# Carry of segment sums between tiles, and zeroing of the tail of the segment-sum arrays in DRAM

A Trainium2 kernel in raw Bass, reviewed for correctness before it was run.

## The reference

~~~python
import numpy as np
import jax
import jax.numpy as jnp
def _softmax(x, axis=-1):
    return jax.nn.softmax(x, axis=axis)
def _gelu(x):
    return jax.nn.gelu(x, approximate=True)
def _silu(x):
    return jax.nn.silu(x)
def _sigmoid(x):
    return jax.nn.sigmoid(x)
def _layernorm(x, axis=-1, eps=1e-05):
    m = jnp.mean(x, axis=axis, keepdims=True)
    v = jnp.var(x, axis=axis, keepdims=True)
    return (x - m) / jnp.sqrt(v + eps)
def _scatter_add(tgt, idx, src, axis=0):
    return tgt.at[idx].add(src)
def _segment_sum(src, seg, n):
    return jax.ops.segment_sum(src, seg, n)
kernel_name = 'mk_gnn_resnorm_d2_gnn_r8_67eeed'
def setup_inputs(seed: int=0):
    np.random.seed(seed)
    _w = jnp.asarray
    def _rec_inputs():
        import jax
        import jax.numpy as jnp
        _gk = jax.random.key(seed)
        x = -0.0009044 + 1 * jax.random.normal(jax.random.fold_in(_gk, 1), (12500, 16), jnp.float32)
        _s = jax.random.randint(jax.random.fold_in(_gk, 2), (200000,), 0, 12500, jnp.int32)
        _d = jax.random.randint(jax.random.fold_in(_gk, 3), (200000,), 0, 12500, jnp.int32)
        _loop = jnp.arange(12500, dtype=jnp.int32)
        src = jnp.concatenate([_s, _d, _loop])
        dst = jnp.concatenate([_d, _s, _loop])
        _o = jnp.argsort(dst, stable=True)
        src = src[_o]
        dst = dst[_o]
        edge_attr_8 = -0.00019784 + 0.999804 * jax.random.normal(jax.random.fold_in(_gk, 12), (412500, 8), jnp.float32)
        edge_weight = jax.random.uniform(jax.random.fold_in(_gk, 14), (412500,), jnp.float32, 0.0, 1)
        return (x, src, dst, edge_attr_8, edge_weight)
    x, src, dst, edge_attr_8, edge_weight = _rec_inputs()
    def _L0_gnn_setup():
        import jax, jax.numpy as jnp
        import numpy as np
        N_NODES = 12500
        N_EDGES = 400000
        F_IN = 16
        F_HID = 32
        def _gcn_conv(x, row, col, edge_w, W, b, num_nodes):
            loop = jnp.arange(num_nodes)
            r = jnp.concatenate([row, loop])
            c = jnp.concatenate([col, loop])
            ew = jnp.concatenate([edge_w, jnp.ones((num_nodes,), dtype=edge_w.dtype)])
            deg = jax.ops.segment_sum(ew, c, num_segments=num_nodes)
            dis = jnp.where(deg > 0, jax.lax.rsqrt(deg), 0.0)
            norm = dis[r] * ew * dis[c]
            xw = x @ W.T
            msg = xw[r] * norm[:, None]
            out = jax.ops.segment_sum(msg, c, num_segments=num_nodes)
            return out + b
        key = jax.random.key(seed)
        ks = jax.random.split(key, 8)
        x = jax.random.normal(ks[0], (N_NODES, F_IN), dtype=jnp.float32)
        edge_index = jax.random.randint(ks[1], (2, N_EDGES), 0, N_NODES, dtype=jnp.int64)
        edge_w = jax.random.uniform(ks[2], (N_EDGES,), dtype=jnp.float32)
        W1 = jax.random.normal(ks[3], (F_HID, F_IN), dtype=jnp.float32) * 0.1
        b1 = jax.random.normal(ks[4], (F_HID,), dtype=jnp.float32) * 0.1
        W2 = jax.random.normal(ks[5], (F_IN, F_HID), dtype=jnp.float32) * 0.1
        b2 = jax.random.normal(ks[6], (F_IN,), dtype=jnp.float32) * 0.1
        return {'x': x, 'edge_index': edge_index, 'edge_w': edge_w, 'W1': W1, 'b1': b1, 'W2': W2, 'b2': b2, 'num_nodes': N_NODES}
    _L0_gnn_all = _L0_gnn_setup()
    _L0_gnn_in = {k: v for k, v in _L0_gnn_all.items() if k in ('W1', 'b1', 'W2', 'b2')}
    del _L0_gnn_all
    def _L1_gnn_setup():
        import jax, jax.numpy as jnp
        import numpy as np
        N = 6250
        E = 100000
        S = 2
        D_NODE_IN, D_EDGE_IN, D, H, D_OUT = (16, 8, 64, 64, 16)
        LN_EPS = 1e-05
        def _mlp(x, w0, b0, w1, b1):
            return jax.nn.silu(x @ w0 + b0) @ w1 + b1
        def _ln(x, g, b):
            m = jnp.mean(x, axis=-1, keepdims=True)
            v = jnp.var(x, axis=-1, keepdims=True)
            return (x - m) * jax.lax.rsqrt(v + LN_EPS) * g + b
        key = jax.random.key(seed)
        ks = iter(jax.random.split(key, 40))
        p = lambda shape: jax.random.normal(next(ks), shape, dtype=jnp.float32) * 0.1
        inp = {'node_feat': jax.random.normal(next(ks), (N, D_NODE_IN), dtype=jnp.float32), 'edge_feat': jax.random.normal(next(ks), (E, D_EDGE_IN), dtype=jnp.float32), 'senders': jax.random.randint(next(ks), (E,), 0, N, dtype=jnp.int32), 'receivers': jax.random.randint(next(ks), (E,), 0, N, dtype=jnp.int32), 'node_enc_w0': p((D_NODE_IN, H)), 'node_enc_b0': p((H,)), 'node_enc_w1': p((H, D)), 'node_enc_b1': p((D,)), 'node_enc_g': jnp.ones((D,), jnp.float32), 'node_enc_beta': jnp.zeros((D,), jnp.float32), 'edge_enc_w0': p((D_EDGE_IN, H)), 'edge_enc_b0': p((H,)), 'edge_enc_w1': p((H, D)), 'edge_enc_b1': p((D,)), 'edge_enc_g': jnp.ones((D,), jnp.float32), 'edge_enc_beta': jnp.zeros((D,), jnp.float32), 'edge_blk_w0': p((S, 3 * D, H)), 'edge_blk_b0': p((S, H)), 'edge_blk_w1': p((S, H, D)), 'edge_blk_b1': p((S, D)), 'edge_blk_g': jnp.ones((S, D), jnp.float32), 'edge_blk_beta': jnp.zeros((S, D), jnp.float32), 'node_blk_w0': p((S, 2 * D, H)), 'node_blk_b0': p((S, H)), 'node_blk_w1': p((S, H, D)), 'node_blk_b1': p((S, D)), 'node_blk_g': jnp.ones((S, D), jnp.float32), 'node_blk_beta': jnp.zeros((S, D), jnp.float32), 'dec_w0': p((D, H)), 'dec_b0': p((H,)), 'dec_w1': p((H, D_OUT)), 'dec_b1': p((D_OUT,))}
        return inp
    _L1_gnn_all = _L1_gnn_setup()
    _L1_gnn_in = {k: v for k, v in _L1_gnn_all.items() if k in ('node_enc_w0', 'node_enc_b0', 'node_enc_w1', 'node_enc_b1', 'node_enc_g', 'node_enc_beta', 'edge_enc_w0', 'edge_enc_b0', 'edge_enc_w1', 'edge_enc_b1', 'edge_enc_g', 'edge_enc_beta', 'edge_blk_w0', 'edge_blk_b0', 'edge_blk_w1', 'edge_blk_b1', 'edge_blk_g', 'edge_blk_beta', 'node_blk_w0', 'node_blk_b0', 'node_blk_w1', 'node_blk_b1', 'node_blk_g', 'node_blk_beta', 'dec_w0', 'dec_b0', 'dec_w1', 'dec_b1')}
    del _L1_gnn_all
    return {'x': x, 'src': src, 'dst': dst, 'edge_attr_8': edge_attr_8, 'edge_weight': edge_weight, 'L0_gnn_W1': _L0_gnn_in['W1'], 'L0_gnn_b1': _L0_gnn_in['b1'], 'L0_gnn_W2': _L0_gnn_in['W2'], 'L0_gnn_b2': _L0_gnn_in['b2'], 'L1_gnn_node_enc_w0': _L1_gnn_in['node_enc_w0'], 'L1_gnn_node_enc_b0': _L1_gnn_in['node_enc_b0'], 'L1_gnn_node_enc_w1': _L1_gnn_in['node_enc_w1'], 'L1_gnn_node_enc_b1': _L1_gnn_in['node_enc_b1'], 'L1_gnn_node_enc_g': _L1_gnn_in['node_enc_g'], 'L1_gnn_node_enc_beta': _L1_gnn_in['node_enc_beta'], 'L1_gnn_edge_enc_w0': _L1_gnn_in['edge_enc_w0'], 'L1_gnn_edge_enc_b0': _L1_gnn_in['edge_enc_b0'], 'L1_gnn_edge_enc_w1': _L1_gnn_in['edge_enc_w1'], 'L1_gnn_edge_enc_b1': _L1_gnn_in['edge_enc_b1'], 'L1_gnn_edge_enc_g': _L1_gnn_in['edge_enc_g'], 'L1_gnn_edge_enc_beta': _L1_gnn_in['edge_enc_beta'], 'L1_gnn_edge_blk_w0': _L1_gnn_in['edge_blk_w0'], 'L1_gnn_edge_blk_b0': _L1_gnn_in['edge_blk_b0'], 'L1_gnn_edge_blk_w1': _L1_gnn_in['edge_blk_w1'], 'L1_gnn_edge_blk_b1': _L1_gnn_in['edge_blk_b1'], 'L1_gnn_edge_blk_g': _L1_gnn_in['edge_blk_g'], 'L1_gnn_edge_blk_beta': _L1_gnn_in['edge_blk_beta'], 'L1_gnn_node_blk_w0': _L1_gnn_in['node_blk_w0'], 'L1_gnn_node_blk_b0': _L1_gnn_in['node_blk_b0'], 'L1_gnn_node_blk_w1': _L1_gnn_in['node_blk_w1'], 'L1_gnn_node_blk_b1': _L1_gnn_in['node_blk_b1'], 'L1_gnn_node_blk_g': _L1_gnn_in['node_blk_g'], 'L1_gnn_node_blk_beta': _L1_gnn_in['node_blk_beta'], 'L1_gnn_dec_w0': _L1_gnn_in['dec_w0'], 'L1_gnn_dec_b0': _L1_gnn_in['dec_b0'], 'L1_gnn_dec_w1': _L1_gnn_in['dec_w1'], 'L1_gnn_dec_b1': _L1_gnn_in['dec_b1']}
def reference(x, src, dst, edge_attr_8, edge_weight, L0_gnn_W1, L0_gnn_b1, L0_gnn_W2, L0_gnn_b2, L1_gnn_node_enc_w0, L1_gnn_node_enc_b0, L1_gnn_node_enc_w1, L1_gnn_node_enc_b1, L1_gnn_node_enc_g, L1_gnn_node_enc_beta, L1_gnn_edge_enc_w0, L1_gnn_edge_enc_b0, L1_gnn_edge_enc_w1, L1_gnn_edge_enc_b1, L1_gnn_edge_enc_g, L1_gnn_edge_enc_beta, L1_gnn_edge_blk_w0, L1_gnn_edge_blk_b0, L1_gnn_edge_blk_w1, L1_gnn_edge_blk_b1, L1_gnn_edge_blk_g, L1_gnn_edge_blk_beta, L1_gnn_node_blk_w0, L1_gnn_node_blk_b0, L1_gnn_node_blk_w1, L1_gnn_node_blk_b1, L1_gnn_node_blk_g, L1_gnn_node_blk_beta, L1_gnn_dec_w0, L1_gnn_dec_b0, L1_gnn_dec_w1, L1_gnn_dec_b1):
    import jax
    import jax.numpy as jnp
    def _L0_gnn_ref(x, edge_index, edge_w, W1, b1, W2, b2, num_nodes):
        import jax, jax.numpy as jnp
        import numpy as np
        N_NODES = 12500
        N_EDGES = 400000
        F_IN = 16
        F_HID = 32
        def _gcn_conv(x, row, col, edge_w, W, b, num_nodes):
            loop = jnp.arange(num_nodes)
            r = jnp.concatenate([row, loop])
            c = jnp.concatenate([col, loop])
            ew = jnp.concatenate([edge_w, jnp.ones((num_nodes,), dtype=edge_w.dtype)])
            deg = jax.ops.segment_sum(ew, c, num_segments=num_nodes)
            dis = jnp.where(deg > 0, jax.lax.rsqrt(deg), 0.0)
            norm = dis[r] * ew * dis[c]
            xw = x @ W.T
            msg = xw[r] * norm[:, None]
            out = jax.ops.segment_sum(msg, c, num_segments=num_nodes)
            return out + b
        row, col = (edge_index[0], edge_index[1])
        h = _gcn_conv(x, row, col, edge_w, W1, b1, num_nodes)
        h = jax.nn.relu(h)
        out = _gcn_conv(h, row, col, edge_w, W2, b2, num_nodes)
        return out
    def _L1_gnn_ref(node_feat, edge_feat, senders, receivers, node_enc_w0, node_enc_b0, node_enc_w1, node_enc_b1, node_enc_g, node_enc_beta, edge_enc_w0, edge_enc_b0, edge_enc_w1, edge_enc_b1, edge_enc_g, edge_enc_beta, edge_blk_w0, edge_blk_b0, edge_blk_w1, edge_blk_b1, edge_blk_g, edge_blk_beta, node_blk_w0, node_blk_b0, node_blk_w1, node_blk_b1, node_blk_g, node_blk_beta, dec_w0, dec_b0, dec_w1, dec_b1):
        import jax, jax.numpy as jnp
        import numpy as np
        N = 6250
        E = 100000
        S = 2
        D_NODE_IN, D_EDGE_IN, D, H, D_OUT = (16, 8, 64, 64, 16)
        LN_EPS = 1e-05
        def _mlp(x, w0, b0, w1, b1):
            return jax.nn.silu(x @ w0 + b0) @ w1 + b1
        def _ln(x, g, b):
            m = jnp.mean(x, axis=-1, keepdims=True)
            v = jnp.var(x, axis=-1, keepdims=True)
            return (x - m) * jax.lax.rsqrt(v + LN_EPS) * g + b
        num_nodes = node_feat.shape[0]
        n = _ln(_mlp(node_feat, node_enc_w0, node_enc_b0, node_enc_w1, node_enc_b1), node_enc_g, node_enc_beta)
        e = _ln(_mlp(edge_feat, edge_enc_w0, edge_enc_b0, edge_enc_w1, edge_enc_b1), edge_enc_g, edge_enc_beta)
        for s in range(S):
            ce = jnp.concatenate([e, n[senders], n[receivers]], axis=-1)
            e = e + _ln(_mlp(ce, edge_blk_w0[s], edge_blk_b0[s], edge_blk_w1[s], edge_blk_b1[s]), edge_blk_g[s], edge_blk_beta[s])
            agg = jax.ops.segment_sum(e.astype(jnp.float32), receivers, num_segments=num_nodes)
            cn = jnp.concatenate([n, agg.astype(n.dtype)], axis=-1)
            n = n + _ln(_mlp(cn, node_blk_w0[s], node_blk_b0[s], node_blk_w1[s], node_blk_b1[s]), node_blk_g[s], node_blk_beta[s])
        return _mlp(n, dec_w0, dec_b0, dec_w1, dec_b1)
    edge_index = jnp.stack([src, dst])
    x = _layernorm(x + _L0_gnn_ref(x, edge_index, edge_weight, L0_gnn_W1, L0_gnn_b1, L0_gnn_W2, L0_gnn_b2, 12500), axis=-1)
    x = _layernorm(x + _L1_gnn_ref(x, edge_attr_8, src, dst, L1_gnn_node_enc_w0, L1_gnn_node_enc_b0, L1_gnn_node_enc_w1, L1_gnn_node_enc_b1, L1_gnn_node_enc_g, L1_gnn_node_enc_beta, L1_gnn_edge_enc_w0, L1_gnn_edge_enc_b0, L1_gnn_edge_enc_w1, L1_gnn_edge_enc_b1, L1_gnn_edge_enc_g, L1_gnn_edge_enc_beta, L1_gnn_edge_blk_w0, L1_gnn_edge_blk_b0, L1_gnn_edge_blk_w1, L1_gnn_edge_blk_b1, L1_gnn_edge_blk_g, L1_gnn_edge_blk_beta, L1_gnn_node_blk_w0, L1_gnn_node_blk_b0, L1_gnn_node_blk_w1, L1_gnn_node_blk_b1, L1_gnn_node_blk_g, L1_gnn_node_blk_beta, L1_gnn_dec_w0, L1_gnn_dec_b0, L1_gnn_dec_w1, L1_gnn_dec_b1), axis=-1)
    return x
_drawn_inputs = setup_inputs
def setup_inputs(seed=0):
    import zlib
    import numpy as np
    out = dict(_drawn_inputs(seed))
    spreads = {'L1_gnn_node_enc_g': (1.0, 0.2),
     'L1_gnn_node_enc_beta': (0.0, 0.1),
     'L1_gnn_edge_enc_g': (1.0, 0.2),
     'L1_gnn_edge_enc_beta': (0.0, 0.1),
     'L1_gnn_edge_blk_g': (1.0, 0.2),
     'L1_gnn_edge_blk_beta': (0.0, 0.1),
     'L1_gnn_node_blk_g': (1.0, 0.2),
     'L1_gnn_node_blk_beta': (0.0, 0.1)}
    factors = {'edge_weight': 8.0,
     'L0_gnn_W1': 7.766,
     'L1_gnn_node_blk_b0': 39.916,
     'L1_gnn_node_blk_b1': 27.2}
    for name, (base, spread) in spreads.items():
        noise = np.random.default_rng([zlib.crc32(name.encode()), seed]).standard_normal(out[name].shape)
        drawn = base * np.exp(spread * noise) if base else spread * noise
        out[name] = jnp.asarray(drawn.astype(out[name].dtype))
    for name, factor in factors.items():
        out[name] = (out[name] * factor).astype(out[name].dtype)
    return out
~~~

## The kernel before

This version gave wrong values:

~~~text
output 0 (12500, 16): relative error 1.020e-01 (under 2e-2 is asked for); farthest at (7010, 13): 0.5978795289993286 for 2.21527361869812
~~~

Parts that the change does not touch are left out, as marked.

~~~python
import concourse.bass as bass
from concourse import mybir
from contextlib import ExitStack
F32, I32, I16, BF16 = mybir.dt.float32, mybir.dt.int32, mybir.dt.int16, mybir.dt.bfloat16
ACT = mybir.ActivationFunctionType
ALU = mybir.AluOpType
AX = mybir.AxisListType
N = 12500
E = 412500
C = 98
NP = 128 * C
G = 8
NIT = 404
NT = NIT * G
NIST = 403
NB = 26
NA_ = 24
PARTS = [(0, 8), (8, 16), (16, NA_), (NA_, NB)]
REST = (NIST * G - 128 * NA_) // (NB - NA_)
TABW = 258
EPS = 1e-5
MAGIC = 1597463007.0
SLOT_TILE = [(s // 2) + 4 * (s % 2) for s in range(G)]
TILE_SLOT = [SLOT_TILE.index(t) for t in range(G)]
# ... lines 25 to 29 left out
class Mark:
# ... lines 31 to 34 left out
    def passed(self, n):
        self.base += n
def bc(ap, shape):
    return ap.to_broadcast(shape)
def build(nc, a, out):
    ctx = ExitStack()
    with ctx:
        def sbuf(c, name, shape, dt=F32):
            return c.enter_context(nc.sbuf_tensor(name, shape, dt))
        def dram(name, shape, dt=F32):
            return nc.dram_tensor(name, shape, dt, kind="Internal").ap()
        def mark(name):
            return Mark(ctx.enter_context(nc.semaphore(name)))
# ... lines 48 to 52 left out
        car_d = dram("car_d", (2, NT))
        seg80_d = dram("seg80_d", (128, NT, 80))
        seg16_d = dram("seg16_d", (128, NT, 16))
        seg64_d = dram("seg64_d", (128, NT, 64))
        same_d = dram("same_d", (NT,))
        chain_d = dram("chain_d", (NT,))
# ... lines 59 to 66 left out
        ps = [ctx.enter_context(nc.psum_tensor(f"ps{i}", [128, 512], F32)) for i in range(6)]
        psw = ctx.enter_context(nc.psum_tensor("psw", [128, 1024], F32))
# ... lines 69 to 77 left out
        L = sbuf(ctx, "L", [128, NB * 80])
# ... lines 79 to 109 left out
        NA = sbuf(ctx, "NA", [128, C, 128])
# ... lines 111 to 126 left out
        def per(ap, n):
            return bc(ap.rearrange("p (q o) -> p q o", o=1), [128, n, 128])
        room = NA[:, :, :].rearrange("p c f -> p (c f)")
        tab = room[0:101, 0:32 * TABW].rearrange("p (q e) -> p q e", e=TABW)
# ... lines 131 to 133 left out
        def tables():
            with ExitStack() as c:
# ... lines 136 to 167 left out
                into = bn[:, :].bitcast(F32)
                iowb = bc(iow[:, :].rearrange("p (o e) -> p o e", o=1), [128, NB, 128])
                lastd = bc(dnat[:, :, 127:128], [101, 32, 128])
                d_pq, d_dst, d_ew, d_ends = mark("d_pq"), mark("d_dst"), mark("d_ew"), mark("d_ends")
                d_ti, d_gi, d_run, d_runs, d_car, d_crs, d_kept = [
# ... lines 173 to 175 left out
                HIT, CUM, BEST, ROW, TI, GI, ZERO, CN, ES, CHAIN, CAR, TAB = range(1, 13)
                P_HIST, P_OFF, P_ROW, P_COL = range(1, 5)
                G_IOTA, G_TRI = 6, 7
                def sp(eng):
# ... lines 180 to 195 left out
                    eng.dma_start(tb_d[NP:NP + 128, :], zrow[:, 0:64]).then_inc(d_kept.sem, 16)
                    for seg_d, F in ((seg80_d, 80), (seg16_d, 16), (seg64_d, 64)):
                        eng.dma_start(seg_d[:, NIST * G:NT, :].rearrange("w t f -> w (t f)"), zrow[:, 0:G * F]).then_inc(d_kept.sem, 16)
                    eng.wait_ge(*v_made(CN))
                    eng.dma_start(run_d[1, :].rearrange("(p q) -> p q", p=101), cn[:, :]).then_inc(d_run.sem, 16)
# ... lines 201 to 242 left out
                def dve(eng):
# ... lines 244 to 314 left out
                    eng.drain()
                    eng.tensor_tensor(dlb, dnat, bc(dnat[:, :, 0:1], [101, 32, 128]), ALU.subtract)
                    eng.wait_ge(*d_crs(16))
                    eng.tensor_copy(tab[:, :, 256:258], crs[:, :, :].rearrange("p f q -> p q f")).then_inc(v_made.sem, 1)
# ... lines 319 to 323 left out
        def weights():
            with ExitStack() as c:
                bsl = sbuf(c, "bsl", [128, NT], I32)
                DC = 7
                gd = [room[:, b * DC * TABW:(b + 1) * DC * TABW].rearrange("p (c e) -> p c e", e=TABW) for b in range(3)]
                hit = [sbuf(c, f"hit{b}", [128, DC, 128]) for b in range(2)]
                dsum = sbuf(c, "dsum", [128, C])
                add2 = [sbuf(c, f"add2{b}", [128, DC, 2]) for b in range(2)]
                dg, nt1, nt2, y = [sbuf(c, f"dg{i}", [128, C]) for i in range(4)]
                xs = ys
                w1t = [sbuf(c, f"w1t{i}", [128, 64]) for i in range(6)]
                b1t = [sbuf(c, f"b1t{i}", [1, 64]) for i in range(6)]
                w0t = [sbuf(c, f"w0t{i}", [128, 64]) for i in range(2)]
                bct = [sbuf(c, f"bct{i}", [64, 1]) for i in range(2)]
                b0t = [sbuf(c, f"b0t{i}", [1, 64]) for i in range(2)]
                mm = [sbuf(c, f"mm{i}", [128, 1]) for i in range(6)]
                mb = [sbuf(c, f"mb{i}", [1, 1]) for i in range(6)]
                both = [sbuf(c, f"bab_f{s}", [1, 128]) for s in range(2)]
                SPLITS = [(e_b1[i], b1t[i], 64, 8) for i in range(3)] + [(n_b1[i], b1t[3 + i], 64, 8) for i in range(3)] + [
                    (bab[s], both[s], 128, 4) for s in range(2)]
                third = [[sbuf(c, f"th{n}_{k}", [1, W * times], BF16) for k in range(3)] for n, (_, _, W, times) in enumerate(SPLITS)]
                rest = [[sbuf(c, f"rest{n}_{k}", [1, W]) for k in range(2)] for n, (_, _, W, times) in enumerate(SPLITS)]
                d_w, d_wa, d_x, d_dl, d_out = [mark(f"d_{n}") for n in ("w", "wa", "x", "dl", "out2")]
                d_gd = [mark(f"d_gd{k}") for k in range(3)]
                d_same, d_chain, d_link, v_clear, v_run = [mark(n) for n in ("d_same", "d_chain", "d_link", "v_clear", "v_run")]
                zero = sbuf(c, "zero", [128, NB])
                v_dl, d_src = mark("v_dl"), mark("d_src")
                v_gd, v_zero, v_third, v_xs = [mark(f"v_{n}") for n in ("gd", "zero", "third", "xs")]
                p_bias = mark("p_bias")
                def colv(v):
                    return v.rearrange("(p o) -> p o", o=1)
                def rowv(v):
                    return v.rearrange("(o f) -> o f", o=1)
                gsrc = [a["L1_gnn_edge_enc_g"], a["L1_gnn_edge_blk_g"][0], a["L1_gnn_edge_blk_g"][1]]
                besrc = [a["L1_gnn_edge_enc_beta"], a["L1_gnn_edge_blk_beta"][0], a["L1_gnn_edge_blk_beta"][1]]
                ngsrc = [a["L1_gnn_node_enc_g"], a["L1_gnn_node_blk_g"][0], a["L1_gnn_node_blk_g"][1]]
                nbsrc = [a["L1_gnn_node_enc_beta"], a["L1_gnn_node_blk_beta"][0], a["L1_gnn_node_blk_beta"][1]]
                w1src = [a["L1_gnn_edge_enc_w1"], a["L1_gnn_edge_blk_w1"][0], a["L1_gnn_edge_blk_w1"][1],
                         a["L1_gnn_node_enc_w1"], a["L1_gnn_node_blk_w1"][0], a["L1_gnn_node_blk_w1"][1]]
                b1src = [a["L1_gnn_edge_enc_b1"], a["L1_gnn_edge_blk_b1"][0], a["L1_gnn_edge_blk_b1"][1],
                         a["L1_gnn_node_enc_b1"], a["L1_gnn_node_blk_b1"][0], a["L1_gnn_node_blk_b1"][1]]
                N_SP, N_ACT, N_ZERO = 6 * 3 + 2 * 8, 4 + 2 + 12 + 4 + 4 + 8 + 5 + 12 + 1, 8
                def sp(eng):
                    eng.dma_start(xf[:, :, :], a["x"].rearrange("(p c) f -> p c f", p=128)).then_inc(d_x.sem, 16)
                    eng.dma_start(dlT[:, :].bitcast(I32), a["dst_s"]).then_inc(d_dl.sem, 16)
                    eng.dma_start(bsl[:, :], a["base_s"].partition_broadcast(128)).then_inc(d_dl.sem, 16)
                    eng.dma_start(ew[:, :], a["ew_s"]).then_inc(d_out.sem, 16)
                    eng.dma_start(dl_d.rearrange("(p n) -> p n", p=101), dlb.rearrange("p q e -> p (q e)")).then_inc(d_out.sem, 16)
                    for i in range(6):
                        eng.dma_start(w1t[i][0:64, :], w1src[i]).then_inc(d_w.sem, 16)
                        eng.dma_start(w1t[i][64:128, :], w1src[i]).then_inc(d_w.sem, 16)
                        eng.dma_start(b1t[i][:, :], rowv(b1src[i])).then_inc(d_w.sem, 16)
                    for s in range(2):
                        eng.dma_start(w0t[s][0:64, :], a["L1_gnn_edge_blk_w0"][s, 0:64, :]).then_inc(d_w.sem, 16)
                        eng.dma_start(w0t[s][64:128, :], a["L1_gnn_edge_blk_w0"][s, 0:64, :]).then_inc(d_w.sem, 16)
                        eng.dma_start(b0t[s][:, :], rowv(a["L1_gnn_edge_blk_b0"][s])).then_inc(d_w.sem, 16)
                        eng.dma_start(nb_w0[s][:, :], a["L1_gnn_node_blk_w0"][s]).then_inc(d_w.sem, 16)
                    eng.wait_ge(*v_zero(N_ZERO))
                    for s in range(2):
                        for h in range(2):
                            half = wab[s][64 * h:64 * h + 64, 128 * h:128 * h + 128]
                            eng.dma_start(half[:, 0:64], a["L1_gnn_edge_blk_w0"][s, 64:128, :]).then_inc(d_w.sem, 16)
                            eng.dma_start(half[:, 64:128], a["L1_gnn_edge_blk_w0"][s, 128:192, :]).then_inc(d_w.sem, 16)
                    eng.wait_ge(*v_dl(1))
                    eng.dma_start(bsl[:, :], a["src_s"]).then_inc(d_src.sem, 16)
                    eng.wait_ge(*v_clear(1))
                    for to, frm, m in ((same, same_d, d_same), (chain, chain_d, d_chain)):
                        eng.dma_start(to[:, 0:NA_], frm[0:128 * NA_].rearrange("(p q) -> p q", p=128)).then_inc(m.sem, 16)
                        eng.dma_start(to[0:REST, NA_:NB], frm[128 * NA_:NIST * G].rearrange("(p q) -> p q", p=REST)).then_inc(m.sem, 16)
                    eng.wait_ge(*d_same(32))
                    eng.wait_ge(*v_run(1))
                    eng.dma_start(links_d[0:128].rearrange("(p o) -> p o", o=1), run[:, NA_ - 1:NA_]).then_inc(d_link.sem, 16)
                    eng.dma_start(links_d[128:256].rearrange("(p o) -> p o", o=1), run[:, NB - 1:NB]).then_inc(d_link.sem, 16)
                    eng.wait_ge(*d_link(32))
                    eng.dma_start(links[:, :], links_d.partition_broadcast(80)).then_inc(d_link.sem, 16)
                    eng.wait_ge(*d_link(48))
                    for n, (dst, _, _, _) in enumerate(SPLITS):
                        for k in range(3):
                            eng.wait_ge(*v_third(3 * n + k + 1))
                            eng.dma_start(dst[k:k + 1, :], third[n][k][:, :]).then_inc(d_out.sem, 16)
                    eng.wait_ge(*v_xs(1))
                    eng.dma_start(xs_d.rearrange("(p c) f -> p (c f)", p=128),
                                  xs[:, :, :].rearrange("p c f -> p (c f)")).then_inc(d_out.sem, 16)
                    eng.wait_ge(*d_out(16 * (3 + 3 * len(SPLITS))))
                    eng.wait_ge(*d_w(16 * N_SP))
                def act(eng):
                    warm(eng)
                    for i in range(2):
                        eng.dma_start(gct[i][0:64, :], colv(gsrc[i])).then_inc(d_wa.sem, 16)
                        eng.dma_start(gct[i][64:128, :], colv(gsrc[i])).then_inc(d_wa.sem, 16)
                        eng.dma_start(bct[i][:, :], colv(besrc[i])).then_inc(d_wa.sem, 16)
                    for i in range(3):
                        eng.dma_start(e_g[i][:, :], gsrc[i].partition_broadcast(128)).then_inc(d_wa.sem, 16)
                        eng.dma_start(e_be[i][:, :], besrc[i].partition_broadcast(128)).then_inc(d_wa.sem, 16)
                        eng.dma_start(n_g[i][:, :], ngsrc[i].partition_broadcast(128)).then_inc(d_wa.sem, 16)
                        eng.dma_start(n_be[i][:, :], nbsrc[i].partition_broadcast(128)).then_inc(d_wa.sem, 16)
                    eng.wait_ge(*v_zero(N_ZERO))
                    eng.dma_start(e_w0[0:8, 0:64], a["L1_gnn_edge_enc_w0"]).then_inc(d_wa.sem, 16)
                    eng.dma_start(e_w0[8:16, 64:128], a["L1_gnn_edge_enc_w0"]).then_inc(d_wa.sem, 16)
                    eng.dma_start(e_b0[0:64, :], colv(a["L1_gnn_edge_enc_b0"])).then_inc(d_wa.sem, 16)
                    eng.dma_start(e_b0[64:128, :], colv(a["L1_gnn_edge_enc_b0"])).then_inc(d_wa.sem, 16)
# ... lines 425 to 458 left out
                def degrees(eng, first, end):
                    for n in range(first, end):
# ... lines 461 to 465 left out
                        eng.wait_ge(*d_gd[k](16 * DC * (n // 3 + 1)))
                        eng.tensor_tensor(h, dst, bc(node, [128, DC, 128]), ALU.is_equal)
                        eng.drain()
                        eng.reduce_sum(cnt[:, lo:lo + DC], h, axis=AX.X)
                        eng.tensor_tensor(ad, gd[k][:, :, 256:258], bc(h[:, :, 0:1], [128, DC, 2]), ALU.mult)
                        eng.drain()
                        eng.tensor_tensor(h, h, wt, ALU.mult).then_inc(v_gd.sem, 1)
                        eng.tensor_tensor(cv, cv, ad[:, :, 1:2], ALU.add)
                        eng.drain()
                        eng.reduce_sum(dsum[:, lo:lo + DC], h, axis=AX.X)
                        eng.drain()
                        eng.tensor_tensor(dv, dv, ad[:, :, 0:1], ALU.add)
                def diagonal(eng, dst, half):
                    eng.memset(dst[:, :], 0.0)
                    eng.drain()
                    eng.tensor_copy(dst[0:64, 0:64], half[0:64, :])
                    eng.tensor_copy(dst[64:128, 64:128], half[64:128, :])
                def split(eng, n):
                    _, left, W, times = SPLITS[n]
                    for k in range(3):
                        eng.drain()
                        eng.tensor_copy(third[n][k][:, :].rearrange("o (s f) -> o s f", s=times),
                                        bc(left[:, :].rearrange("o (s f) -> o s f", s=1), [1, times, W])).then_inc(v_third.sem, 1)
                        if k < 2:
                            eng.drain()
                            eng.tensor_tensor(rest[n][k][:, :], left[:, :], third[n][k][:, 0:W], ALU.subtract)
                            left = rest[n][k]
                def dve(eng):
                    eng.memset(same[:, :], 0.0)
                    eng.memset(zero[:, :], 0.0)
                    eng.memset(chain[:, :], 0.0).then_inc(v_clear.sem, 1)
                    eng.memset(e_w0[:, :], 0.0).then_inc(v_zero.sem, 1)
                    eng.memset(g_w1[:, :], 0.0).then_inc(v_zero.sem, 1)
                    eng.memset(g_w2[:, :], 0.0).then_inc(v_zero.sem, 1)
                    eng.memset(n_w0[:, :, :], 0.0).then_inc(v_zero.sem, 1)
                    for s in range(2):
                        eng.memset(wab[s][:, :], 0.0).then_inc(v_zero.sem, 1)
                    eng.memset(d_w0[:, :], 0.0).then_inc(v_zero.sem, 1)
                    eng.memset(d_w1[:, :], 0.0).then_inc(v_zero.sem, 1)
                    eng.wait_ge(*d_dl(32))
                    eng.tensor_tensor(dlT[:, :], dlT[:, :].bitcast(I32), bsl[:, :], ALU.subtract).then_inc(v_dl.sem, 1)
                    degrees(eng, 0, 2)
                    eng.wait_ge(*d_chain(32))
                    eng.tensor_tensor_scan(run[:, 0:NA_], chain[:, 0:NA_], zero[:, 0:NA_], 1.0, ALU.mult, ALU.add)
                    eng.tensor_tensor_scan(run[:, NA_:NB], chain[:, NA_:NB], zero[:, NA_:NB], 1.0, ALU.mult, ALU.add)
                    eng.drain().then_inc(v_run.sem, 1)
                    eng.memset(srcT[:, NT:NT + 8 * G], 0)
                    eng.wait_ge(*d_src(16))
                    eng.tensor_copy(srcT[:, 0:NT], bsl[:, :])
                    degrees(eng, 2, 12)
                    eng.wait_ge(*d_w(16 * N_SP))
                    eng.wait_ge(*d_wa(16 * N_ACT))
                    for i in range(6):
                        eng.reduce_sum(mm[i][:, :], w1t[i][:, :], axis=AX.X)
                        eng.reduce_sum(mb[i][:, :], b1t[i][:, :], axis=AX.X)
# ... lines 521 to 548 left out
                    eng.drain()
                    eng.tensor_tensor(xs[:, :, :], xf[:, :, :], bc(dis[:, :].rearrange("p (c o) -> p c o", o=1), [128, C, 16]),
                                      ALU.mult).then_inc(v_xs.sem, 1)
                in_block(nc, {"sync": sp, "scalar": act, "gpsimd": pool, "vector": dve, "tensor": pe})
        weights()
        def drive(eng, step, tail):
            for j in range(11):
                step(j, j // 8, j % 8)
            with eng.Fori(1, (NIST - 3) // 8) as i:
                for b in range(3, 11):
                    step(i * 8 + b, i, b)
            for j in range(NIST, NIST + tail):
                step(j, j // 8, j % 8)
        def turns(k, d):
            return (NIST - k + d - 1) // d
        def stage(j, off):
            return not isinstance(j, int) or 0 <= j - off < NIST
        def done(eng, sem, j, off):
            v = j - (off - 1)
# ... lines 568 to 575 left out
        def settle(eng, sem):
            eng.sem_inc(sem, 1)
        iow8 = bc(iow[:, :].rearrange("p (o e) -> p o e", o=1), [128, G, 128])
        def onehot(eng, P, columns, j):
            return eng.tensor_tensor(P[:, :, :], bc(columns.rearrange("p (o e) -> p o e", o=1), [128, G, 128]),
                                     bc(dlT[:, bass.ds(j * G, G)].rearrange("p (s o) -> p s o", o=1), [128, G, 128]),
                                     ALU.is_equal)
        L_BW, L_Z, L_PT, L_PRE, L_LN, L_SEG, L_ST, L_SUM = 2, 2, 3, 4, 5, 6, 7, 7
# ... lines 584 to 586 left out
        s_m = [ctx.enter_context(nc.semaphore(f"e_mark{b}")) for b in range(2)]
# ... lines 588 to 591 left out
        def rows_of(FS):
            return L[:, 0:NB * FS].rearrange("p (q f) -> p q f", f=FS)
        def last_rows(eng, seg_d, FS, first, end):
            for n in range(first, end):
                for q in range(*PARTS[n]):
                    eng.indirect_dma_start(
                        out=rows_of(FS)[:, q, :], out_offset=None, in_=seg_d.rearrange("w t f -> (w t) f"),
                        in_offset=bass.IndirectOffsetOnAxis(ap=lidx[:, q:q + 1], axis=0)).then_inc(s_last[n].sem, 16)
        def edge_loop(tag, FG, table, seg_d, mlp=None, attr=False, expand=False, zsrc=None, zw=None, zout=None, ew2=None, counted=None):
            L_GA = 2 if expand else 3
            FS = (64 if mlp else 0) + (FG if ew2 is not None else 0)
            FM = FS - FG if ew2 is not None else 64
            SP_ = 128 if FS == 80 else FS
            seg_rows = seg_d.rearrange("w t f -> w (t f)")
            with ExitStack() as c:
                def many(name, shape, dt=F32, n=2):
                    return [sbuf(c, f"{tag}_{name}{b}", shape, dt) for b in range(n)]
                def landings(name, n):
                    return [Mark(c.enter_context(nc.semaphore(f"{tag}_{name}{b}"))) for b in range(n)]
                columns = psw[:, 512:640] if expand else ps[4][:, 0:128]
                L_DONE = L_SUM + 1 if mlp and zout is not None and not attr else L_ST
                ix = many("ix", [128, G], I32, n=8)
                gt = many("gt", [128, G, FG], n=8)
                P = many("P", [128, G, 128])
                R = many("R", [128, G, FS])
                sg = many("sg", [128, G * FS])
                if mlp:
# ... lines 619 to 621 left out
                    DZ = 8 if summed else 4
# ... lines 623 to 663 left out
                def pool(eng):
# ... lines 665 to 674 left out
                    for k in range(2):
                        eng.wait_ge(*s_so[k](16 * (128 * NA_ // G // 2)))
                    last_rows(eng, seg_d, FS, 0, 3)
                def dve(eng):
                    eng.tensor_copy(columns, iow[:, :])
# ... lines 680 to 682 left out
                    if counted == 0:
                        eng.tensor_tensor(NA[:, :, 64:128], bc(cnt[:, :].rearrange("p (c o) -> p c o", o=1), [128, C, 64]),
                                          bc(e_be[0][:, :].rearrange("p (o f) -> p o f", o=1), [128, C, 64]), ALU.mult)
                    elif counted is not None:
                        for k in range(C):
# ... lines 688 to 691 left out
                    def step(j, i, b):
# ... lines 693 to 707 left out
                        if stage(j, L_LN):
# ... lines 709 to 711 left out
                            if ew2 is not None:
                                landed(eng, s_g, G, i, b, L_LN)
                                eng.tensor_tensor(R[k][:, :, FM:FS], gt[k8][:, :, :],
                                                  bc(ew2[:, bass.ds((j - L_LN) * G, G)].rearrange("p (s o) -> p s o", o=1),
                                                     [128, G, FG]), ALU.mult).then_inc(v_msg.sem, 1)
                        if stage(j, 0) and ew2 is not None:
                            indices(j, b)
                        if stage(j, L_LN):
                            k = (b - L_LN) % 2
                            if mlp:
# ... lines 722 to 730 left out
                                eng.tensor_tensor(R[k][:, :, 0:64], ps[2 + k][:, :].rearrange("p (s f) -> p s f", s=G),
                                                  bc(yy[:, :].rearrange("p (s o) -> p s o", o=1), [128, G, 64]),
                                                  ALU.mult).then_inc(v_ln.sem, 1)
                    drive(eng, step, L_SUM if mlp and summed else L_LN)
# ... lines 735 to 848 left out
                for m in (v_p, p_seg, a_seg):
                    m.passed(NIST)
                v_ix.passed(NIST + 3)
                for m in (a_h, p_pre, p_x, a_sq, v_ln) if mlp else ():
                    m.passed(NIST)
                if expand:
                    v_pt.passed(NIST)
                for k in range(8):
                    s_g[k].passed(16 * G * turns(k, 8))
# ... lines 858 to 865 left out
                if attr:
                    p_rt.passed(NIST)
                    a_rt.passed(NIST)
                if mlp and summed:
                    p_rt.passed(NIST)
                    v_sum.passed(NIST)
                if ew2 is not None:
                    v_msg.passed(NIST)
        GROUPS = [(g, min(8, C - g)) for g in range(0, C, 8)]
        s_part = mark("s_part")
        s_sum = [mark(f"s_sum{n}") for n in range(len(GROUPS))]
        v_end, p_end, v_car, p_car, v_lb = [mark(n) for n in ("v_end", "p_end", "v_car", "p_car", "v_lb")]
        class Sums:
            def __init__(self, c, tag, seg_d, FS, agg, room):
                self.FS, self.agg, self.seg_d = FS, agg, seg_d
                self.rows = seg_d.rearrange("w t f -> (w t) f")
                self.L = rows_of(FS)
                self.add = room[:, 0:NB * FS].rearrange("p (q f) -> p q f", f=FS)
                self.ends = room[0:FS, NB * FS:NB * FS + 256]
                self.carry = room[0:FS, NB * FS + 256:NB * FS + 513]
            def pool_sums(self, eng):
                last_rows(eng, self.seg_d, self.FS, 3, 4)
                eng.wait_ge(*v_lb(1))
                eng.dma_start(self.seg_d[0, 0:128 * NA_, :].rearrange("(p q) f -> p q f", p=128), self.L[:, 0:NA_, :],
                              accum_op=ALU.add).then_inc(s_part.sem, 16)
                eng.dma_start(self.seg_d[0, 128 * NA_:NIST * G, :].rearrange("(p q) f -> p q f", p=REST), self.L[0:REST, NA_:NB, :],
                              accum_op=ALU.add).then_inc(s_part.sem, 16)
                eng.wait_ge(*s_part(32))
# ... lines 894 to 898 left out
            def pe(self, eng):
                FS = self.FS
# ... lines 901 to 909 left out
            def dve(self, eng):
                FS, L = self.FS, self.L
                eng.memset(self.carry[:, 0:1], 0.0)
                for n, (q0, q1) in enumerate(PARTS):
                    eng.wait_ge(*s_last[n](16 * (q1 - q0)))
                    eng.tensor_tensor(L[:, q0:q1, :], L[:, q0:q1, :],
                                      bc(same[:, q0:q1].rearrange("p (q o) -> p q o", o=1), [128, q1 - q0, FS]), ALU.mult)
                    for q in range(q0, q1):
                        if q not in (0, NA_):
                            eng.drain()
                            last = eng.scalar_tensor_tensor(out=L[:, q, :], in0=L[:, q - 1, :], scalar=chain[:, q:q + 1], in1=L[:, q, :],
                                                            op0=ALU.mult, op1=ALU.add)
                    if q1 >= NA_:
                        last.then_inc(v_end.sem, 1)
                eng.wait_ge(*p_end(2))
                eng.tensor_copy(self.ends[:, :], ps[0][0:FS, 0:256])
                eng.drain()
                eng.tensor_tensor_scan(self.carry[:, 1:257], links[0:FS, :], self.ends[:, :], 0.0, ALU.mult, ALU.add).then_inc(v_car.sem, 1)
                eng.wait_ge(*p_car(1))
                for n, (q0, q1) in enumerate(((0, NA_), (NA_, NB))):
                    eng.tensor_tensor(self.add[:, q0:q1, :],
                                      bc(ps[1][:, 128 * n:128 * n + FS].rearrange("p (o f) -> p o f", o=1), [128, q1 - q0, FS]),
                                      bc(run[:, q0:q1].rearrange("p (q o) -> p q o", o=1), [128, q1 - q0, FS]), ALU.mult)
                eng.drain()
                eng.memset(L[:, :, :], 0.0).then_inc(v_lb.sem, 1)
            def passed(self):
                for m, n in ((s_part, 32), (v_end, 2), (p_end, 2), (v_car, 1), (p_car, 1), (v_lb, 1)):
                    m.passed(n)
                for m, (q0, q1) in zip(s_last, PARTS):
                    m.passed(16 * (q1 - q0))
                for m, (_, n) in zip(s_sum, GROUPS):
                    m.passed(16 * n)
        def landed_group(n):
            return s_sum[n](16 * GROUPS[n][1])
        def rounds(order, behind, go):
            for r in range(len(GROUPS) + max(behind)):
                for s in order:
                    if 0 <= r - behind[s] < len(GROUPS):
                        go(s, r - behind[s])
        def need(eng, m, n):
            if n > 0:
                eng.wait_ge(*m(n))
        def all16(ap):
            return ap[:, :, :].rearrange("p c f -> p (c f)")
        def b16(v):
            return bc(v[:, :].rearrange("p (c o) -> p c o", o=1), [128, C, 16])
        def norm16(eng, x, t1, st):
            eng.reduce_sum(st[0][:, :], x[:, :, :], axis=AX.X)
            eng.drain()
# ... lines 959 to 970 left out
            return eng.tensor_tensor(x[:, :, :], x[:, :, :], b16(st[2]), ALU.mult)
        edge_loop("g1", 16, xs_d, seg80_d, mlp=(e_w1[0], e_b1[0]), attr=True, zout=z_d, ew2=ew, counted=0)
        def conv1():
            with ExitStack() as c:
                room = sbuf(c, "c1_room", [128, NT])
                agg = sbuf(c, "agg80", [128, C, 80])
                tx = sbuf(c, "tx", [128, C, 16])
                sums = Sums(c, "ns80", seg80_d, 80, agg, room)
                xT = [room[0:64, 256 * k:256 * k + 256] for k in range(2)]
                hT = [room[:, 512 + 256 * k:768 + 256 * k] for k in range(2)]
                v_tx, p_xt, a_xt, p_hid, a_hid, p_y, v_y, s_ys = [
                    mark(n) for n in ("c_vtx", "c_pxt", "c_axt", "c_phid", "c_ahid", "c_py", "c_vy", "c_sys")]
                ORDER, BEHIND = (2, 3, 0, 1), (0, 0, 1, 1)
# ... lines 984 to 1033 left out
                def dve(eng):
# ... lines 1035 to 1037 left out
                    def go(s, n):
                        k, (g, m) = n % 2, GROUPS[n]
                        dv = bc(dis[:, g:g + m].rearrange("p (c o) -> p c o", o=1), [128, m, 16])
                        if s == 3:
                            eng.wait_ge(*p_y(n + 1))
                            eng.tensor_tensor(ys[:, g:g + m, :], ps[4 + k][:, 0:16 * m].rearrange("p (c f) -> p c f", f=16),
                                              dv, ALU.mult).then_inc(v_y.sem, 1)
                        if s == 0:
                            tv, av, sv = tx[:, g:g + m, :], agg[:, g:g + m, 0:64], NA[:, g:g + m, 64:128]
                            eng.wait_ge(*landed_group(n))
                            eng.tensor_tensor(tv, tv, agg[:, g:g + m, 64:80], ALU.add)
                            eng.tensor_tensor(av, av, bc(e_g[0][:, :].rearrange("p (o f) -> p o f", o=1), [128, m, 64]), ALU.mult)
                            eng.drain()
                            eng.tensor_tensor(tv, tv, dv, ALU.mult).then_inc(v_tx.sem, 1)
# ... lines 1052 to 1055 left out
        conv1()
        edge_loop("g2", 16, ys_d, seg16_d, ew2=ew)
        n_in, n_t, n_x, n_h, n_hid, n_mlp, n_sq, n_ss, n_rr, n_new, n_nt, n_nT, n_u, n_out, n_dec, n_fin, n_end = [
            mark(f"n_{n}") for n in ("in", "t", "x", "h", "hid", "mlp", "sq", "ss", "rr", "new", "nt", "nT", "u", "out", "dec", "fin", "end")]
        n_ab = [mark(f"n_ab{k}") for k in range(2)]
        def node_phase(tag, seg_d, w0, b0, stage_i, edges=None, nxt=None):
            with ExitStack() as c:
                enc, dec = edges is None, nxt is None
                FS = 16 if enc else 64
# ... lines 1065 to 1071 left out
                AB = two("AB", [128, 8, 128]) if not dec else None
# ... lines 1073 to 1076 left out
                own = sbuf(c, f"{tag}_own", [128, C, 16]) if enc else None
                sums = Sums(c, f"{tag}_ns", seg_d, FS, agg, room)
                st = [sbuf(c, f"{tag}_st{i}", [128, C]) for i in range(4)] if dec else None
                t1 = agg[:, :, 0:16] if dec else None
                n_groups = len(GROUPS)
                ORDER, BEHIND = (6, 2, 3, 4, 7, 5, 0, 1), (0, 0, 1, 1, 2, 2, 3, 3)
# ... lines 1083 to 1102 left out
                def pe(eng):
                    sums.pe(eng)
                    def go(s, n):
                        k, (g, m) = n % 2, GROUPS[n]
                        W = 64 * m
# ... lines 1108 to 1121 left out
                        if s == 2:
                            eng.wait_ge(*n_x(n + 1))
                            need(eng, n_hid, n)
                            if enc:
                                for i in range(m // 2):
                                    K = min(64, 16 * m)
# ... lines 1128 to 1171 left out
                def act(eng):
                    warm(eng)
                    def go(s, n):
                        k, (g, m) = n % 2, GROUPS[n]
                        W = 64 * m
# ... lines 1177 to 1209 left out
                def dve(eng):
                    if enc:
                        eng.tensor_tensor(own[:, :, :], ys[:, :, :], b16(dis), ALU.mult)
                        eng.drain()
                        eng.tensor_tensor(own[:, :, :], own[:, :, :], bc(g_b2[:, :].rearrange("p (o f) -> p o f", o=1), [128, C, 16]), ALU.add)
                        eng.drain()
                        eng.tensor_tensor(own[:, :, :], own[:, :, :], xf[:, :, :], ALU.add)
                    if dec:
                        eng.tensor_tensor(xf[:, :, :], xf[:, :, :], bc(d_b1[:, :].rearrange("p (o f) -> p o f", o=1), [128, C, 16]), ALU.add)
                    sums.dve(eng)
                    eng.drain()
                    def convolved(n):
                        g, m = GROUPS[n][0], sum(m for _, m in GROUPS[n:n + 2])
                        av, xv, s16, v16, y16, t16, m16 = [agg[:, g:g + m, :], xf[:, g:g + m, :]] + [z[:, 0:m] for z in (ss, vv, yy, tt, mq)]
                        def wide(v):
                            return bc(v.rearrange("p (c o) -> p c o", o=1), [128, m, 16])
                        for i in range(n, min(n + 2, n_groups)):
                            eng.wait_ge(*landed_group(i))
# ... lines 1228 to 1247 left out
                    def go(s, n):
# ... lines 1249 to 1252 left out
                        elif s == 0:
                            av, sv = agg[:, g:g + m, :], NA[:, g:g + m, 64:128]
                            eng.wait_ge(*landed_group(n))
                            eng.tensor_tensor(av, av, bc(e_g[edges][:, :].rearrange("p (o f) -> p o f", o=1), [128, m, 64]), ALU.mult)
                            eng.drain()
                            eng.tensor_tensor(sv, sv, av, ALU.add).then_inc(n_in.sem, 1)
                        if s == 4:
                            s8, v8, y8, t8, m8 = [z[:, 0:m] for z in (ss, vv, yy, tt, mq)]
                            x8 = ps[3 + k][:, 0:64 * m].rearrange("p (c f) -> p c f", f=64)
                            gb = bc(n_g[stage_i][:, :].rearrange("p (o f) -> p o f", o=1), [128, m, 64])
                            bb = bc(n_be[stage_i][:, :].rearrange("p (o f) -> p o f", o=1), [128, m, 64])
                            nv, rv, new = NA[:, g:g + m, 0:64], rr[:, 0:m, :], nw[k][:, 0:m, :]
                            eng.wait_ge(*n_sq(n + 1))
# ... lines 1266 to 1270 left out
                            eng.drain()
                            eng.tensor_tensor(rv, x8, bc(y8.rearrange("p (c o) -> p c o", o=1), [128, m, 64]), ALU.mult).then_inc(n_rr.sem, 1)
                            eng.drain()
                            eng.tensor_tensor(rv, rv, gb, ALU.mult)
# ... lines 1275 to 1296 left out
                n_ab[1].passed(32 * (n_groups // 2))
        node_phase("ne", seg16_d, n_w0, n_b0[0], 0, nxt=0)
        cg.close()
        edge_loop("s0", 64, ta_d, seg64_d, mlp=(e_w1[1], e_b1[1]), expand=True, zsrc=z_d, zw=zw[0], zout=e_d, counted=1)
        node_phase("n0", seg64_d, nb_w0[0], n_b0[1], 1, edges=1, nxt=1)
        edge_loop("s1", 64, ta_d, seg64_d, mlp=(e_w1[2], e_b1[2]), expand=True, zsrc=e_d, zw=zw[1], counted=2)
        node_phase("n1", seg64_d, nb_w0[1], n_b0[2], 2, edges=2)
def kernel(**inputs):
# ... lines 1305 to 1339 left out
    for n, x in arr.items():
        x = _np.ascontiguousarray(x)
        arrays[f"in_{n}"] = x
        args[n] = nc.dram_tensor(f"in_{n}", x.shape, _mybir.dt.from_np(x.dtype), kind="ExternalInput").ap()
    out = nc.dram_tensor("out_0", (N, 16), _mybir.dt.float32, kind="ExternalOutput").ap()
# ... lines 1345 to 1348 left out
~~~

## The change

The segment sums are kept per tile, and a node that spans several tiles needs its earlier partial sums added into row 0 of the later tile. The change feeds the computed carry to the accumulating DMAs: the per-partition chain in `L` plus the carry that enters each partition, held in `self.add`. It also writes zeros to the last eleven iterations' rows of `seg80_d`, `seg16_d` and `seg64_d` during the weights phase. The tail gathers issued near the end of each edge loop then only meet defined memory.

~~~diff
--- before.py
+++ after.py
@@ -346,8 +346,9 @@
                 d_w, d_wa, d_x, d_dl, d_out = [mark(f"d_{n}") for n in ("w", "wa", "x", "dl", "out2")]
                 d_gd = [mark(f"d_gd{k}") for k in range(3)]
                 d_same, d_chain, d_link, v_clear, v_run = [mark(n) for n in ("d_same", "d_chain", "d_link", "v_clear", "v_run")]
                 zero = sbuf(c, "zero", [128, NB])
+                blank = sbuf(c, "blank", [128, G * 80])
                 v_dl, d_src = mark("v_dl"), mark("d_src")
                 v_gd, v_zero, v_third, v_xs = [mark(f"v_{n}") for n in ("gd", "zero", "third", "xs")]
                 p_bias = mark("p_bias")
                 def colv(v):
@@ -396,8 +397,12 @@
                     eng.dma_start(links_d[128:256].rearrange("(p o) -> p o", o=1), run[:, NB - 1:NB]).then_inc(d_link.sem, 16)
                     eng.wait_ge(*d_link(32))
                     eng.dma_start(links[:, :], links_d.partition_broadcast(80)).then_inc(d_link.sem, 16)
                     eng.wait_ge(*d_link(48))
+                    for seg_d, F in ((seg80_d, 80), (seg16_d, 16), (seg64_d, 64)):
+                        eng.dma_start(seg_d[:, (NIST - 11) * G:NIST * G, :].rearrange("w (s t) f -> w s (t f)", t=G),
+                                      bc(blank[:, 0:G * F].rearrange("p (o n) -> p o n", o=1), [128, 11, G * F])).then_inc(d_link.sem, 16)
+                    eng.wait_ge(*d_link(96))
                     for n, (dst, _, _, _) in enumerate(SPLITS):
                         for k in range(3):
                             eng.wait_ge(*v_third(3 * n + k + 1))
                             eng.dma_start(dst[k:k + 1, :], third[n][k][:, :]).then_inc(d_out.sem, 16)
@@ -492,8 +497,9 @@
                             left = rest[n][k]
                 def dve(eng):
                     eng.memset(same[:, :], 0.0)
                     eng.memset(zero[:, :], 0.0)
+                    eng.memset(blank[:, :], 0.0)
                     eng.memset(chain[:, :], 0.0).then_inc(v_clear.sem, 1)
                     eng.memset(e_w0[:, :], 0.0).then_inc(v_zero.sem, 1)
                     eng.memset(g_w1[:, :], 0.0).then_inc(v_zero.sem, 1)
                     eng.memset(g_w2[:, :], 0.0).then_inc(v_zero.sem, 1)
@@ -930,9 +936,9 @@
                     eng.tensor_tensor(self.add[:, q0:q1, :],
                                       bc(ps[1][:, 128 * n:128 * n + FS].rearrange("p (o f) -> p o f", o=1), [128, q1 - q0, FS]),
                                       bc(run[:, q0:q1].rearrange("p (q o) -> p q o", o=1), [128, q1 - q0, FS]), ALU.mult)
                 eng.drain()
-                eng.memset(L[:, :, :], 0.0).then_inc(v_lb.sem, 1)
+                eng.tensor_tensor(L[:, :, :], L[:, :, :], self.add[:, :, :], ALU.add).then_inc(v_lb.sem, 1)
             def passed(self):
                 for m, n in ((s_part, 32), (v_end, 2), (p_end, 2), (v_car, 1), (p_car, 1), (v_lb, 1)):
                     m.passed(n)
                 for m, (q0, q1) in zip(s_last, PARTS):
~~~

## The check

The check is the build for the chip, then a run in the instruction-level simulator with its race detector on. The run must end, and the outputs must be finite and agree with the reference within bounds. The ways it can end:

A. it passes
B. a data race: two accesses to the same memory (SBUF, PSUM or DRAM) that nothing orders, a PSUM bank conflict among them
C. a semaphore race: a wait that different increments can meet, or an increment or clear that is not ordered with a wait and can change what the wait sees
D. deadlock or hang: instructions wait on each other for ever, whether the build finds the cycle, the simulator stops, or the run times out
E. NaN or inf turns up in an output or on the way
F. wrong values: finite, but they differ from the reference by more than the check allows
G. a read of memory that was never written or still holds another tile's data, or an access out of bounds
H. the build refuses the kernel: no space, an operand or instruction that the hardware rules do not allow, or a check of the builder such as low-precision accumulation
I. the chip stops the program with an error

## The review, before the run

**Carry arithmetic.** `L[:, q, :]` becomes same·last plus chain·`L[:, q - 1, :]`, restarting at q = 0 and q = 24. `ends` goes through `tensor_tensor_scan` with `links`, the full product of `chain` per partition. `self.add` is the incoming carry times `run`, the running product from 1.0. The value at q is therefore the local chain plus run·carry, which is `L + self.add`. The replaced `memset` sent zeros to DRAM, so every node crossing a tile boundary lost its earlier part. About 3222 boundaries over 12500 nodes touch roughly a quarter of the nodes, which can explain an error of 0.10.

**Ordering of the new add.** The two writes of `self.add` cover q 0..24 and 24..26, and `eng.drain()` stands before the read. PE's reads of `L` finish before `p_end(2)`, which DVE has already waited for. The pool waits `v_lb(1)` before both accumulating DMAs, and the new instruction carries that increment. Safe.

**Aliasing of `room`.** In `conv1`, `xT` and `hT` overlap `self.add` (columns 0..2080). They are filled from work that follows `v_tx`, which DVE raises only after `sums.dve`. DVE raises nothing between the writes of `self.add` and `v_lb`. Any other engine ordered after those writes is therefore also ordered after the new read. The `room` of `node_phase` is not shown, but the same argument holds.

**Partitions 76..127 of part 3.** REST = (3224 − 3072)/2 = 76. Above that, `same` and `chain` are zero, so `run` is zero, and only `L[0:REST, ...]` is stored. The gathered rows there must still be finite. A NaN times zero would stay NaN, and if PE moves `L` with a matmul against an identity it would spread to every column.

**`blank`.** It is written by DVE before the `chain` memset that raises `v_clear`, and SP waits `v_clear(1)` long before reading it. `same` already relies on this scheme. The tile costs 640·4 = 2560 bytes per partition, in a phase whose large visible tile is `bsl` at 12.9 KB.

**The new DMAs.** The destination is t = 3136..3224, viewed as [128, 11, 8F]. The source is [128, 1, 8F] broadcast to 11 with step 0 and a contiguous last dimension. The Trainium skill's DMA page allows a source to repeat. That is about 1408 runs over 16 engines, far below the descriptor limit. The region does not meet the zeroed rows 3224..3232.

**`d_link`.** Increments are 32, then 16 (48), then 3·16 (96). Each wait precedes the next group, so no wait can be met by the wrong increment. `d_link(96)` completes inside the block, so the loops' stores to the same rows come afterwards. SP then goes on to `v_third`, which does not depend on these DMAs.

**Early gathers.** The pool waits 16·192 on each `s_so`, so iterations 0..383 and t < 3072 have landed, exactly the range of PARTS 0..2. Later rows may still be in flight. By these waits alone iterations 384..402 can be missing, and the blanked range covers only the last eleven of them. If `lidx` names only the previous tile, zeros there never reach a result. Part 3 is gathered in the next block.

**Least trusted place.** This is the gathered content of `L`, which the old `memset` kept out of DRAM. A wrong `lidx` would have been hidden and would now reach the output. The construction of `lidx`, `same_d` and `chain_d` is not visible. Races, hangs and capacity were exercised by the earlier version, which ran to the comparison.

Chances: A 0.64, B 0.05, C 0.01, D 0.02, E 0.10, F 0.11, G 0.03, H 0.03, I 0.01.

Forecast: A.

## The result

The version passed the check.

## Why

The earlier run decides the first point. With `eng.memset(L[:, :, :], 0.0).then_inc(v_lb.sem, 1)` the two accumulating DMAs added zeros, and the run ended finite with relative error 1.020e-01. The changed version puts `L + self.add` there and passes.

**Arithmetic.** `L[:, q, :]` holds the chain started inside its own partition, restarting at q = 0 and q = 24. `self.add` holds the entering carry times `run`, and `run` starts from 1.0, so it includes the chain factor of the first column. The recurrence is linear, so the sum is the full carry. Storing `self.add` alone would drop part of the sum for nodes that span tiles, and storing `L` alone would drop the entering carry times `run`.

**Order on DVE.** Two `tensor_tensor` instructions fill `self.add`, for q 0..24 and 24..26. An `eng.drain()` stands between them and the new read. The new add in front of that drain could have read stale bytes.

**Order into the pool.** The new instruction carries the only `v_lb` increment, as the `memset` did, and `pool_sums` waits `v_lb(1)` before either DMA. `passed` still advances `v_lb` by 1, so the next phase's count stays right.

**Gathers against the accumulate.** A gathered last row may be the very row that receives the accumulate, if a tile holds a single node. DVE waits `s_last[n](16 * (q1 - q0))`, that is 128, 128, 128 and 32, before it computes. All gathers have therefore landed before `v_lb` lets the DMAs start. The two DMAs write the disjoint ranges 0..3072 and 3072..3224.

**The blank source.** DVE clears `blank` before the drain in `eng.drain().then_inc(v_run.sem, 1)`. SP waits `v_run(1)` before the new DMAs, besides `v_clear(1)`. A clear placed after that drain would have lost this cover.

**Blank writes against later stores.** Six DMAs on `d_link` give 32, 48 and finally 96, and SP waits for each total. `eng.wait_ge(*d_link(96))` holds SP inside the block until the zeros have landed. A zero that landed late could overwrite a row stored by the edge loop. The view is 88 rows as [128, 11, 8F] on both sides. It ends at row 3224, where the older zeroed rows start.

**Masked rows.** From partition 76 up, columns 24 and 25 have `chain` and `same` equal to zero, and only `L[0:REST, NA_:NB, :]` is stored. A NaN there would survive the multiplication. The pass shows that none reached an output.

**What stays open.** Both edits were made together and no run separates them. From the code, blanking alone should not repair the values, because the accumulating DMAs would still have added zeros; this is not run. Whether the add alone would pass is also not run. The exact need for eleven iterations depends on `lidx` and on the loop's store waits, which the evidence does not settle.

## On a chip

The simulator pass does not show the timing of the tail on a chip, where the gathers for q below 24 start after 384 iterations have landed while later stores may still be in flight; that they touch only landed rows rests on `lidx`, whose construction is not printed, and was not run on a chip. The Trainium skill's page "DMA: Bandwidth & Descriptors" says that an accumulating DMA can lose another write to the same bytes that lands in between, so the edge loop's stores to these rows have to have landed before it there as well, besides the waits on `s_last`, `v_lb` and `s_part` that order the gathers before it and later work after it.

## The review in hindsight

The forecast of A was right. The step that decided it was working out that the value is "the local chain plus run·carry, which is `L + self.add`", and then following that value through `eng.drain()` and `v_lb(1)` to the DMAs. The estimate that about a quarter of the nodes cross a tile boundary tied the earlier error to the zeros being sent.

The review gave its ordering of `blank` only one of the waits that the code offers. It named `v_clear` and the precedent of `same`, but SP also waits `v_run(1)`, which sits on a DVE drain after the clear.

It also did not state that every gather is finished before the accumulate writes row 0. The waits on `s_last` show this directly.

Why eleven iterations are blanked was not worked out in the review and remains open. On its caution about a NaN in masked rows, the pass shows that none reached an output.

## What to carry to other kernels

When a change lets a computed value flow where zeros flowed before, check the whole chain that made the value, masked rows included, because the earlier run did not exercise it in the output. When an instruction that carries a semaphore increment is replaced, check that the new one carries the same count and that its new inputs are ordered before it. Before an accumulating DMA, list every other access to the same bytes and name the wait that finishes each one before it, or that holds it until the accumulate has landed. When rows are pre-filled with zeros, wait for the full DMA count before a later phase may write the same rows.
